# A change to a kernel

A Trainium2 kernel in raw Bass. Each change is traced through the code before it is run; then its result is given, and at the end why.

## The inputs

The reference program's inputs, by name, type and shape:

~~~text
x: float32 [16, 64, 512]
ctx_4096: float32 [16, 64, 512]
mask_BxSxS2_ff0: float32 [16, 64, 64]
g_xattn: float32 [2]
g_ffn: float32 [2]
L0_xattn_Wq: float32 [64, 64]
L0_xattn_bq: float32 [64]
L0_xattn_Wk: float32 [64, 64]
L0_xattn_bk: float32 [64]
L0_xattn_Wv: float32 [64, 64]
L0_xattn_bv: float32 [64]
L0_xattn_Wo: float32 [64, 64]
L0_xattn_bo: float32 [64]
L0_ffn_W_base: float32 [512, 512]
L0_ffn_b_base: float32 [512]
L0_ffn_W_router: float32 [8, 512]
L0_ffn_lora_A: float32 [8, 16, 512]
L0_ffn_lora_B: float32 [8, 512, 16]
L1_xattn_wq: float32 [512, 4096]
L1_xattn_wk: float32 [512, 1024]
L1_xattn_wv: float32 [512, 1024]
L1_xattn_wo: float32 [4096, 512]
L1_ffn_gate_qweight: int32 [64, 1376]
L1_ffn_gate_scales: float32 [4, 1376]
L1_ffn_gate_qzeros: int32 [4, 172]
L1_ffn_gate_g_idx: int32 [512]
L1_ffn_up_qweight: int32 [64, 1376]
L1_ffn_up_scales: float32 [4, 1376]
L1_ffn_up_qzeros: int32 [4, 172]
L1_ffn_up_g_idx: int32 [512]
L1_ffn_down_qweight: int32 [172, 512]
L1_ffn_down_scales: float32 [10, 512]
L1_ffn_down_qzeros: int32 [10, 64]
L1_ffn_down_g_idx: int32 [1376]
~~~

## The kernel

This version passes the check below. Parts that the changes do not touch are left out, as marked.

~~~python
from contextlib import ExitStack
import numpy as np
import concourse.bass as bass
from concourse import mybir
F32 = mybir.dt.float32
F32R = mybir.dt.float32r
I32 = mybir.dt.int32
U32 = mybir.dt.uint32
BF16 = mybir.dt.bfloat16
ALU = mybir.AluOpType
ACT = mybir.ActivationFunctionType
AX = mybir.AxisListType
P = 128
B, C, D = 16, 64, 512
TOK = B * C
NT = TOK // P
BT = P // C
DC = D // P
HALF = 512
NHALF = TOK // HALF
TPH = HALF // P
# ... lines 22 to 28 left out
NE, RANK = 8, 16
LORA_SCALE = 32.0 / 16.0
NQ, NKV, DK = 32, 8, 128
# ... lines 32 to 47 left out
def build_program(nc, a, out):
    with ExitStack() as top:
        def sbuf(ctx, name, shape, dt=F32):
            return ctx.enter_context(nc.sbuf_tensor(name, shape, dt))
        ps = top.enter_context(nc.psum_tensor("ps", [P, 8, 512], F32))
        x = sbuf(top, "x", [P, NT, D])
        ident = sbuf(top, "ident", [P, P])
# ... lines 55 to 60 left out
        g = dict(ps=ps, x=x, ident=ident, gate=gate, stats=stats, mv=mv, veps=veps, rstd=rstd, mhalf=mhalf)
        g["piece_landed"] = [top.enter_context(nc.semaphore(f"piece_landed{i}")) for i in range(2)]
        g["iota"] = sbuf(top, "iota", [P, NE])
# ... lines 64 to 70 left out
        with ExitStack() as first:
            g["stage"] = sbuf(first, "stage", [P, 2, 2 * D])
            shared = sbuf(first, "shared", [P, 8 * TOK])
            views = carve(shared, ("qT", GRP * TOK), ("kT", TOK), ("v", NT * DK), ("ra", 2 * HALF), ("rb", 2 * HALF))
# ... lines 75 to 78 left out
            views = carve(shared, ("wb_raw", DC * D), ("la_raw", DC * (NE * RANK + NE)), ("lb", D), ("bb", D), ("gi", INTER),
                          ("srow", INTER), ("rest", INTER), ("zq0", INTER // PACK), ("zq1", INTER // PACK))
            g["wb_raw"] = views["wb_raw"].rearrange("p (c n) -> p c n", c=DC)
            g["la_raw"] = views["la_raw"].rearrange("p (c n) -> p c n", c=DC)
# ... lines 83 to 87 left out
            for name in ("xh", "xl", "ch", "cl"):
                g[name] = sbuf(first, name, [P, DC, TOK], F32R)
            for part in ("h", "l"):
                g["wq" + part] = sbuf(first, "wq" + part, [P, DC, GRP * DK], F32R)
                g["wkv" + part] = sbuf(first, "wkv" + part, [P, 2, DC, DK], F32R)
            routed_lora(nc, a, g)
            rotary_attention(nc, a, g)
        with ExitStack() as last:
            for name in ("xh", "xl"):
                g[name] = sbuf(last, name + "4", [P, DC, TOK], F32R)
# ... lines 98 to 102 left out
def stage_view(g, kv, piece):
    buf = g["stage"][:, (5 * kv + piece) % 2, :]
    if piece == KV:
        return buf.rearrange("p (j c n) -> p j c n", j=2, c=DC)
    if piece in (Q01, Q23):
        return buf.rearrange("p (c n) -> p c n", c=DC)
    return buf.rearrange("p (h n) -> p h n", h=2)
def piece_view(g, kv, piece, part):
    if piece == KV:
        return g["wkv" + part][:, :, :, :]
    if piece in (Q01, Q23):
        half = piece - Q01
        return g["wq" + part][:, :, half * 2 * DK:(half + 1) * 2 * DK]
    half = piece - O01
    return g["wo" + part][:, kv % 2, 2 * half:2 * half + 2, :]
def load_piece(sp, a, g, kv, piece):
# ... lines 119 to 123 left out
    if piece == KV:
        for j, w in enumerate(("wk", "wv")):
# ... lines 126 to 137 left out
def high_piece(act, g, kv, piece):
    n = 5 * kv + piece
    act.wait_ge(g["piece_landed"][n % 2], landed_count(n))
    act.activation(piece_view(g, kv, piece, "h"), stage_view(g, kv, piece), ACT.Copy).then_inc(g["high_ready"], 1)
# ... lines 142 to 146 left out
def windowed_attention(nc, a, g):
    ps, x, ident, gate = g["ps"], g["x"], g["ident"], g["gate"]
    stats, mv, veps, rstd, mhalf = g["stats"], g["mv"], g["veps"], g["rstd"], g["mhalf"]
    with ExitStack() as ctx:
# ... lines 151 to 162 left out
        xn = sb("xn", [P, 2, D])
# ... lines 164 to 208 left out
        S = [ps[:, 0, :], ps[:, 1, :]]
# ... lines 210 to 218 left out
        def products(eng, i, part):
            w0 = GW * part
# ... lines 221 to 226 left out
        def _(sp):
# ... lines 228 to 231 left out
            for j, w in enumerate(("Wq", "Wk", "Wv", "Wo")):
                sp.dma_start(w4[:, j, :], a[w]).then_inc(const_landed, 16)
            for j, w in enumerate(("bq", "bk", "bv", "bo")):
# ... lines 235 to 238 left out
            sp.dma_start(ident[:, :], a["ident"]).then_inc(const_landed, 16)
# ... lines 240 to 250 left out
        def _(pool):
            pool.memset(kpad[:, :, :], 0.0).then_inc(pad_zeroed, 1)
            pool.memset(vpad[:, :, :], 0.0).then_inc(pad_zeroed, 1)
            pool.memset(mhalf[:, :], -0.5).then_inc(half_set, 1)
            pool.memset(g["srow"], 0.0).then_inc(g["cleared"], 1)
            for zq in g["zq"]:
                pool.memset(zq, 0).then_inc(g["cleared"], 1)
            pool.wait_ge(half_set, 1)
            pool.wait_ge(var_ready, 1)
            pool.tensor_tensor(rstd[:, 0:1], veps[:, 0:1], mhalf[:, 0:1], ALU.pow).then_inc(rstd_ready, 1)
            pool.wait_ge(var_ready, 2)
            pool.tensor_tensor(rstd[:, 1:NT], veps[:, 1:NT], mhalf[:, 1:NT], ALU.pow).then_inc(rstd_ready, 1)
            for s in range(NT + 1):
                if s < NT:
                    pool.wait_ge(qkv_ready, 3 * s + 2)
# ... lines 266 to 271 stand in the diff
                        pool.wait_ge(r_ready, WIN * i + 2 * w + 4)
                        if i >= 1 and w == 0:
# ... lines 274 to 282 stand in the diff
            act.dma_start(spread_f[:, :, :], a["spread"].rearrange("p (w c) -> p w c", w=WG)).then_inc(const_landed, 16)
            act.dma_start(graw[:, 0:2], a["g_xattn"].partition_broadcast(P)).then_inc(const_landed, 16)
            act.dma_start(graw[:, 2:4], a["g_ffn"].partition_broadcast(P)).then_inc(const_landed, 16)
            act.wait_ge(const_landed, 16 * (NCONST + 3))
            act.activation(gate[:, :], graw[:, :], ACT.Tanh).then_inc(gate_ready, 1)
            act.wait_ge(gate_ready, 1)
            act.activation(gbo[:, :], bias[:, 3:4], ACT.Copy, scale=gate[:, 0:1]).then_inc(gate_ready, 1)
            act.activation(spread[:, :, :], spread_f[:, :, :], ACT.Copy).then_inc(spread_ready, 1)
            act.wait_ge(pad_zeroed, 2)
            def project(i):
                act.wait_ge(qkv_done, 3 * i + 1)
                if i >= 2:
                    act.wait_ge(prod_ready, (PARTS - 1) * (i - 1))
                    act.wait_ge(last_prod_ready, i - 1)
                act.activation(q[:, i % 2, :], M, ACT.Identity, bias=bias[:, 0:1]).then_inc(qkv_ready, 1)
                act.wait_ge(qkv_done, 3 * i + 2)
                act.activation(kpad[:, i % 2, PAD_L:PAD_L + D], RING[0], ACT.Identity, bias=bias[:, 1:2])\
                   .then_inc(qkv_ready, 1)
                act.wait_ge(qkv_done, 3 * i + 3)
                if i >= 3:
                    act.wait_ge(r_ready, WIN * (i - 2))
                act.activation(vpad[:, i % 3, PAD_L:PAD_L + D], RING[1], ACT.Identity, bias=bias[:, 2:3])\
                   .then_inc(qkv_ready, 1)
            def output(i):
                act.wait_ge(out_done, i + 1)
                if i >= 1:
                    act.wait_ge(x_ready, i)
# ... lines 310 to 320 stand in the diff
                       .then_inc(exp_ready, 1)
                if s >= 2:
                    output(s - 2)
                if 1 <= s <= NT:
                    act.wait_ge(back_done, s)
                    if s >= 2:
                        act.wait_ge(spread_done, WIN * (s - 1))
                    act.activation(ath[:, :, :], T2, ACT.Copy).then_inc(ath_ready, 1)
                if s + 1 < NT:
                    project(s + 1)
                if s < NT:
                    act.wait_ge(prod_used, 4 * (s + 1))
# ... lines 333 to 338 stand in the diff
            def link(ins):
                chain[0] += 1
                ins.then_inc(dve_step, 1)
                dve.wait_ge(dve_step, chain[0])
            def statistics(i):
                dve.wait_ge(x_landed[i], 16)
                link(dve.bn_stats(stats[:, i, :], x[:, i, :]))
                link(dve.bn_aggr(mv[:, i, :], stats[:, i, :]))
            def normalise(i):
                dve.wait_ge(rstd_ready, 1 if i == 0 else 2)
                if i >= 2:
                    dve.wait_ge(qkv_done, 3 * (i - 2) + 1)
                dve.tensor_scalar(xn[:, i % 2, :], x[:, i, :], mv[:, i, 0:1], rstd[:, i:i + 1],
                                  ALU.subtract, ALU.mult).then_inc(xn_ready, 1)
            def part_of_products(i, part):
                if i >= 1:
                    dve.wait_ge(prod_used, 4 * (i - 1) + part + 1)
                products(dve, i, part).then_inc(prod_ready, 1)
# ... lines 357 to 363 left out
            for s in range(NT + 2):
# ... lines 365 to 393 left out
                if 1 <= s <= NT:
                    i = s - 1
                    for n, w in enumerate(ORDER):
# ... lines 397 to 405 left out
        def _(pe):
            pe.wait_ge(const_landed, 16 * (NCONST + 3))
            def project(i):
# ... lines 409 to 411 left out
                pe.matmul(M, w4[:, 0, :], xn[:, i % 2, :], start=True, stop=True).then_inc(qkv_done, 1)
# ... lines 413 to 417 left out
            def reduce_heads(i, part):
                if part < PARTS - 1:
                    pe.wait_ge(prod_ready, (PARTS - 1) * i + part + 1)
                else:
                    pe.wait_ge(last_prod_ready, i + 1)
                if i >= 1 and part == 0:
                    pe.wait_ge(sc_ready, i)
                for u in (2 * part, 2 * part + 1):
# ... lines 426 to 436 left out
            def scores_turned(i):
                pe.wait_ge(sc_ready, i + 1)
                for b in range(D // P):
                    for grp in range(2):
                        last = pe.transpose(T_time[:, b, grp, :], sc[:, grp, b * P:(b + 1) * P], ident[:, :])
                last.then_inc(fwd_done, 1)
            project(0)
            for s in range(NT + 2):
# ... lines 445 to 451 left out
                if s >= 1:
                    pe.wait_ge(att_ready, s)
                    for grp in range(2):
                        for b in range(D // P):
                            last = pe.transpose(T2[:, grp, b * P:(b + 1) * P],
                                                att[:, b, grp * WG:(grp + 1) * WG, :].rearrange("p w h -> p (w h)"), ident[:, :])
# ... lines 458 to 463 left out
                if s >= 1:
# ... lines 465 to 468 left out
                    for n, w in enumerate(ORDER):
# ... lines 470 to 482 left out
def norm_sems(sem, tag):
    names = ("xn_ready", "xt_done", "xh_ready", "xl_ready")
# ... lines 485 to 490 left out
    dve.wait_ge(st["sums_done"], NT)
    for i in range(NT):
        last = dve.bn_aggr(g["mv"][:, i, :], g["stats"][:, i, :])
    last.then_inc(st["aggr_done"], 1)
    dve.wait_ge(st["aggr_done"], 1)
    dve.tensor_scalar(g["veps"][:, :], g["mv"][:, :, 1], EPS, None, ALU.add).then_inc(st["var_ready"], 1)
def row_scales(pool, g, st):
    pool.wait_ge(st["var_ready"], 1)
    pool.tensor_tensor(g["rstd"][:, :], g["veps"][:, :], g["mhalf"][:, :], ALU.pow).then_inc(st["rstd_ready"], 1)
def norm_rows(dve, g, n, xn, i):
    if i >= 2:
        dve.wait_ge(n["xt_done"], i - 1)
    dve.tensor_scalar(xn[:, i % 2, :], g["x"][:, i, :], g["mv"][:, i, 0:1], g["rstd"][:, i:i + 1],
# ... lines 504 to 528 stand in the diff
        norm_high(act, g, n, banks, i)
def norm_tensor(pe, g, n, xn, banks):
    for i in range(NT):
        norm_turn(pe, g, n, xn, banks, i)
def three_passes(pe, dst, lhs, rhs, chunks, first=True, final=True):
    for c in range(chunks):
        (lh, ll), (rh, rl) = lhs(c), rhs(c)
        pe.matmul(dst, lh, rh, start=(first and c == 0), stop=False)
        pe.matmul(dst, lh, rl, start=False, stop=False)
        last = pe.matmul(dst, ll, rh, start=False, stop=(final and c == chunks - 1))
    return last
def lora_loads(sp, a, g):
    er = NE * RANK
    landed = g["lora_landed"]
# ... lines 543 to 558 left out
def scales_scalar(act, g, m, k):
    ncols = MATS[m][2]
    rows, rest, cols = g["rows"], g["rest"], slice(COL0[m], COL0[m] + ncols)
    if k == 0:
        act.wait_ge(g["scales_landed"], 48 * (m + 1))
        act.activation(rows[0:96, cols], g["srow"][0:96, 0:ncols], ACT.Copy).then_inc(g["scales_step"], 1)
    elif k == 1:
        act.wait_ge(g["rest_ready"], 2 * m + 1)
        act.activation(rows[32:64, cols], rest[32:64, 0:ncols], ACT.Copy).then_inc(g["scales_step"], 1)
        act.activation(rows[64:96, cols], rest[64:96, 0:ncols], ACT.Copy).then_inc(g["scales_step"], 1)
    else:
        act.wait_ge(g["rest_ready"], 2 * m + 2)
        act.activation(rows[64:96, cols], rest[64:96, 0:ncols], ACT.Copy).then_inc(g["parts_ready"], 1)
def scales_pool(pool, g, m, k):
    ncols = MATS[m][2]
    cols = slice(COL0[m], COL0[m] + ncols)
    before = (g["srow"] if k == 0 else g["rest"])[0:96, 0:ncols]
    pool.wait_ge(g["scales_step"], 3 * m + (1 if k == 0 else 3))
    pool.tensor_tensor(g["rest"][0:96, 0:ncols], before, g["rows"][0:96, cols], ALU.subtract).then_inc(g["rest_ready"], 1)
# ... lines 578 to 588 left out
def routed_lora(nc, a, g):
    ps, x, ident, gate = g["ps"], g["x"], g["ident"], g["gate"]
    ER = NE * RANK
    with ExitStack() as ctx:
# ... lines 593 to 596 left out
        xn = sb("b_xn", [P, 2, D])
        wbh = sb("wbh", [P, DC, D], F32R)
        wbl = sb("wbl", [P, DC, D], F32R)
        lah = sb("lah", [P, DC, ER + NE], F32R)
        lal = sb("lal", [P, DC, ER + NE], F32R)
        gb = sb("gb", [P, D])
        lgT = sb("lgT", [NE, TOK])
        hT = sb("hT", [P, TOK])
        lg = sb("lg", [P, NT, NE])
# ... lines 606 to 613 left out
        wa = sb("wa", [P, NT, NE])
        wc = sb("wc", [P, NT, NE])
        wx = sb("wx", [P, 2, ER])
        hwT = sb("hwT", [P, 2, P])
        c_raw = sb("c_raw", [P, 2, HALF])
# ... lines 619 to 627 left out
        n = norm_sems(sem, "n")
        st = stat_sems(sem)
        c_landed = [sem(f"c_landed{i}") for i in range(2)]
        ch_ready = sem("ch_ready")
        cl_ready = sem("cl_ready")
        small_done = sem("small_done")
        small_ready = sem("small_ready")
        lg_done = sem("lg_done")
        lg_ready = sem("lg_ready")
        diff_ready = sem("diff_ready")
        e2_ready = sem("e2_ready")
        wx_ready = sem("wx_ready")
        wxT_done = sem("wxT_done")
# ... lines 641 to 647 stand in the diff
        @block.sync
        def _(sp):
            cT = a["ctxT"].rearrange("(c p) t -> p c t", p=P)
            for u in range(DC * NHALF):
                c, h = u % DC, u // DC
                if u >= 2:
                    sp.wait_ge(cl_ready, u - 1)
                if u == 2:
                    load_groups(sp, a, g, 2)
                sp.dma_start(c_raw[:, u % 2, :], cT[:, c, h * HALF:(h + 1) * HALF]).then_inc(c_landed[u % 2], 16)
            load_piece(sp, a, g, 0, Q23)
            load_piece(sp, a, g, 0, O01)
        @block.gpsimd
        def _(pool):
            pool.wait_ge(g["lora_landed"], 16 * LORA_LOADS)
            pool.wait_ge(wh_ready, 1)
            pool.tensor_tensor(lal[:, :, :], la_raw[:, :, :], lah[:, :, :].bitcast(F32), ALU.subtract).then_inc(wl_ready, 1)
# ... lines 665 to 670 left out
            for u in range(DC * NHALF):
                c, h = u % DC, u // DC
                t = slice(h * HALF, (h + 1) * HALF)
                pool.wait_ge(ch_ready, u + 1)
                pool.tensor_tensor(cl[:, c, t], c_raw[:, u % 2, :], ch[:, c, t].bitcast(F32), ALU.subtract).then_inc(cl_ready, 1)
            for piece in (KV, Q01, Q23):
                low_piece(pool, g, 0, piece)
            row_scales(pool, g, st)
        @block.scalar
        def _(act):
            act.wait_ge(g["lora_landed"], 16 * LORA_LOADS)
            act.activation(lah[:, :, :], la_raw[:, :, :], ACT.Copy).then_inc(wh_ready, 1)
            norm_scalar(act, g, n, XT)
# ... lines 684 to 694 stand in the diff
                c, h = u % DC, u // DC
                act.wait_ge(c_landed[u % 2], 16 * (u // 2 + 1))
                act.activation(ch[:, c, h * HALF:(h + 1) * HALF], c_raw[:, u % 2, :], ACT.Copy).then_inc(ch_ready, 1)
            for piece in (KV, Q01, Q23):
                high_piece(act, g, 0, piece)
        @block.vector
        def _(dve):
            norm_vector(dve, g, n, xn, XT)
            chain = [0]
            def link(ins):
                chain[0] += 1
                ins.then_inc(step, 1)
                dve.wait_ge(step, chain[0])
            GROUP_STEPS = 7
            def groups_of(m, k):
                _, rows_of, ncols, groups = MATS[m]
                f, t = gf[:, 0:rows_of], neg[:, 0:rows_of]
                z = slice(96, 128)
                gi, zq = g["gi"][m % 2], g["zq"][m % 2]
                if k == 0:
                    dve.wait_ge(g["idx_landed"][m % 2], 32 * (m // 2 + 1))
                    link(dve.tensor_copy(f, gi[:, 0:rows_of]))
                elif k == 1:
                    link(dve.tensor_scalar(t, f, 0.0, float(groups), ALU.is_lt, ALU.mult))
                elif k == 2:
                    link(dve.tensor_tensor(f, f, t, ALU.add))
                elif k == 3:
                    link(dve.tensor_scalar(f, f, float(groups - 1), 0.0, ALU.min, ALU.max))
                elif k == 4:
                    dve.tensor_scalar(g["onehot"][:, ROW0[m]:ROW0[m] + rows_of], f, gnum[:, 0:1], None, ALU.is_equal)
                elif k == 5:
                    for j in range(PACK):
                        last = dve.tensor_scalar(gi[z, j:ncols:PACK], zq[z, 0:ncols // PACK], BITS * j, 15,
                                                 ALU.logical_shift_right, ALU.bitwise_and)
                    link(last)
                else:
# ... lines 731 to 739 stand in the diff
                last = dve.max(top8[:, i, :], lg[:, i, :])
            link(last)
            for i in range(NT):
                last = dve.max_index(idx[:, i, :], top8[:, i, :], lg[:, i, :])
            link(last)
            dve.tensor_tensor(dl[:, :], top8[:, :, 1], top8[:, :, 0], ALU.subtract).then_inc(diff_ready, 1)
            link(dve.tensor_copy(idxf[:, :, :], idx[:, :, :]))
            dve.wait_ge(e2_ready, 1)
            link(dve.tensor_scalar(den[:, :], e2[:, :], 1.0, None, ALU.add))
            link(dve.reciprocal(w1[:, :], den[:, :]))
            link(dve.tensor_tensor(w2[:, :], w1[:, :], e2[:, :], ALU.mult))
            for i in range(NT):
                dve.tensor_scalar(wa[:, i, :], iota[:, :], idxf[:, i, 0:1], w1[:, i:i + 1], ALU.is_equal, ALU.mult)
                last = dve.tensor_scalar(wc[:, i, :], iota[:, :], idxf[:, i, 1:2], w2[:, i:i + 1], ALU.is_equal, ALU.mult)
            link(last)
            link(dve.tensor_tensor(wa[:, :, :], wa[:, :, :], wc[:, :, :], ALU.add))
            def widen(i):
                if i >= 2:
                    dve.wait_ge(wxT_done, i - 1)
                dve.tensor_scalar(wx[:, i % 2, :].rearrange("p (e r) -> p e r", e=NE),
# ... lines 760 to 765 stand in the diff
                    widen(i + 1)
                if i < NT:
                    dve.wait_ge(wxT_done, i + 1)
                    if i >= 2:
                        dve.wait_ge(out_done, i - 1)
                    dve.tensor_tensor(hwT[:, i % 2, :], ps[:, WX, 0:P], hT[:, i * P:(i + 1) * P], ALU.mult)\
                       .then_inc(hw_ready, 1)
                if i >= 1:
                    j = i - 1
                    dve.wait_ge(out_done, i)
                    dve.wait_ge(xb_ready, i)
                    dve.scalar_tensor_tensor(x[:, j, :], ps[:, OUT[j % 4], :], gate[:, 2:3], x[:, j, :], ALU.mult, ALU.add)\
                       .then_inc(x_ready, 1)
                    dve.wait_ge(x_ready, i)
                    row_sums(dve, g, st, j)
                if i < GROUP_STEPS:
                    groups_of(2, i)
            row_variances(dve, g, st)
        @block.tensor
# ... lines 785 to 803 stand in the diff
                    pe.wait_ge(x_ready, i - 3)
                three_passes(pe, ps[:, OUT[i % 4], :], lambda c: (g["xh"][:, c, t], g["xl"][:, c, t]),
                             lambda c: (wbh[:, c, :], wbl[:, c, :]), DC, final=False)
            def experts(i):
                pe.wait_ge(wx_ready, i + 1)
# ... lines 809 to 821 stand in the diff
    ps, x, ident, gate = g["ps"], g["x"], g["ident"], g["gate"]
    wqh, wql, wkvh, wkvl = g["wqh"], g["wql"], g["wkvh"], g["wkvl"]
    SCALE = float(np.float32(1.0) / np.sqrt(np.float32(DK)))
    SLOTS = NKV * NHALF
    STEPS = SLOTS * TPH
    NROT = 1 + GRP
    with ExitStack() as ctx:
        def sb(name, shape, dt=F32):
            return ctx.enter_context(nc.sbuf_tensor(name, shape, dt))
        def sem(name):
            return ctx.enter_context(nc.semaphore("c_" + name))
        ch, cl = g["ch"], g["cl"]
        cs = sb("cs", [P, 2, C])
        mask = sb("mask", [P, NT, C])
        woh = g["woh"] = sb("woh", [P, 2, GRP, D], F32R)
        wol = g["wol"] = sb("wol", [P, 2, GRP, D], F32R)
        vT = sb("vT", [P, HALF])
# ... lines 839 to 846 left out
        xn = bd[:, :, :, :].rearrange("p b h k -> p b (h k)")
        n = norm_sems(sem, "n")
        st = stat_sems(sem)
        low_ready = g["low_ready"]
        qT, kT, v, ra, rb = (g[name] for name in ("qT", "kT", "v", "ra", "rb"))
        loaded = sem("loaded")
# ... lines 853 to 861 left out
        masked = sem("masked")
        max_ready = sem("max_ready")
        shifted = sem("shifted")
        exp_ready = sem("exp_ready")
        sum_ready = sem("sum_ready")
        rs_ready = sem("rs_ready")
        bd_ready = sem("bd_ready")
        aT_done = sem("aT_done")
        aT_ready = sem("aT_ready")
        pv_done = sem("pv_done")
        oh_ready, ol_ready = sem("oh_ready"), sem("ol_ready")
        wo_done = sem("wo_done")
        x_ready = sem("x_ready")
# ... lines 875 to 880 stand in the diff
            sp.dma_start(cs[:, :, :], a["rope"].rearrange("p (a t) -> p a t", a=2)).then_inc(loaded, 16)
            sp.dma_start(mask[:, :, :], a["mask"].rearrange("(i b) q k -> (b q) i k", b=BT)).then_inc(loaded, 16)
            load_piece(sp, a, g, 0, O23)
            for kv in range(1, NKV):
                for piece in range(5):
                    load_piece(sp, a, g, kv, piece)
        def piece_due(m):
            slot, j = m // TPH, m % TPH
            if slot // NHALF + 1 >= NKV:
                return None
            return {(0, 1): KV, (0, 2): Q01, (1, 0): Q23, (1, 1): O01, (1, 2): O23}.get((slot % NHALF, j))
        BANK_OF = (0, 0, 1, 0, 1)
        ROTARY_OF = {0: (0,), 1: (1, 2), 2: (3,), 3: (4,)}
        @block.gpsimd
        def _(pool):
            def rotary_sum(slot, p):
                r = NROT * slot + p
                h = slot % NHALF
                pool.wait_ge(rope_a, r + 1)
                if slot >= NHALF:
                    pool.wait_ge(sc_done, TPH * (slot - 1))
                dst = (kT[:, :] if p == 0 else qT[:, p - 1, :])[:, h * HALF:(h + 1) * HALF]
# ... lines 903 to 914 left out
            for m in range(STEPS):
                slot, j = m // TPH, m % TPH
# ... lines 917 to 920 left out
                if piece_due(m) is not None:
                    low_piece(pool, g, slot // NHALF + 1, piece_due(m))
            row_scales(pool, g, st)
        @block.scalar
        def _(act):
            def high_part(kv, piece):
                if piece == KV:
                    act.wait_ge(vproj_done, NHALF * kv)
                elif piece in (Q01, Q23):
                    act.wait_ge(proj_done, NROT * (NHALF * kv - 1) + 2 * (piece - Q01) + 3)
# ... lines 931 to 933 left out
            def values_out(slot):
# ... lines 935 to 937 left out
                act.activation(vT[:, :], ps[:, PROJ[1], :], ACT.Copy).then_inc(vT_ready, 1)
            def values(slot):
                h = slot % NHALF
                act.wait_ge(vtr_done, slot + 1)
                if slot >= NHALF:
                    act.wait_ge(pv_done, TPH * (slot - 1))
                act.activation(v[:, h * TPH:(h + 1) * TPH, :], ps[:, TR, :].rearrange("p (i d) -> p i d", i=TPH),
                               ACT.Copy).then_inc(v_ready, 1)
            def exps(m):
                act.wait_ge(shifted, m + 1)
                act.activation(s[:, m % 2, :, :], s[:, m % 2, :, :], ACT.Exp).then_inc(exp_ready, 1)
            def turned(m):
                act.wait_ge(aT_done, m + 1)
                if m >= 1:
                    act.wait_ge(pv_done, m)
                act.activation(aT[:, :], ps[:, TR, :], ACT.Copy).then_inc(aT_ready, 1)
            def high_out(m):
                act.wait_ge(pv_done, m + 1)
                if m >= 2:
# ... lines 957 to 966 stand in the diff
            for m in range(STEPS + 2):
                slot, j = m // TPH, m % TPH
                if m >= 2:
                    turned(m - 2)
                if m < STEPS:
                    exps(m)
                if piece_due(m) is not None:
                    high_part(slot // NHALF + 1, piece_due(m))
                if m >= 2:
                    high_out(m - 2)
                if slot + 1 < SLOTS:
                    if j == 0:
                        values_out(slot + 1)
# ... lines 980 to 982 left out
        def _(dve):
            def rotary(slot, p):
# ... lines 985 to 991 left out
                nb = HALF // C
# ... lines 993 to 997 left out
            def maximum(m):
# ... lines 999 to 1002 left out
                bank = ps[:, SCB[m % 2], :].rearrange("p (h k) -> p h k", h=GRP)
                for b in range(BT):
                    rows = slice(b * C, (b + 1) * C)
# ... lines 1006 to 1012 left out
            def sums(m):
# ... lines 1014 to 1019 left out
                    dve.wait_ge(aT_done, m - 1)
                for b in range(BT):
                    rows = slice(b * C, (b + 1) * C)
                    dve.tensor_tensor(bd[rows, m % 2, :, b * C:(b + 1) * C], s[rows, m % 2, :, :],
                                      rs[rows, m % 2, :].unsqueeze(2).broadcast_to([C, GRP, C]), ALU.mult)\
                       .then_inc(bd_ready, 1)
            def low_out(m):
                dve.wait_ge(oh_ready, m + 1)
                dve.tensor_tensor(ol[:, m % 2, :], ps[:, PV, :], oh[:, m % 2, :].bitcast(F32), ALU.subtract).then_inc(ol_ready, 1)
            def add(m):
                i = m % NT
                dve.wait_ge(wo_done, m + 1)
                dve.scalar_tensor_tensor(x[:, i, :], ps[:, WO[m % 2], :], gate[:, 1:2], x[:, i, :], ALU.mult, ALU.add)\
                   .then_inc(x_ready, 1)
# ... lines 1034 to 1047 stand in the diff
            for m in range(STEPS + 3):
                slot, j = m // TPH, m % TPH
                if m >= 3:
                    low_out(m - 3)
                if m < STEPS:
                    maximum(m)
                if slot + 1 < SLOTS:
                    rotary(slot + 1, ROTARY_OF[j][0])
                if m >= 3:
                    add(m - 3)
                if m < STEPS:
                    sums(m)
                if slot + 1 < SLOTS and j == 1:
                    rotary(slot + 1, ROTARY_OF[j][1])
            row_variances(dve, g, st)
        @block.tensor
        def _(pe):
            def project(slot, p):
                kv, h = slot // NHALF, slot % NHALF
                r = NROT * slot + p
                t = slice(h * HALF, (h + 1) * HALF)
# ... lines 1069 to 1077 left out
                if p == 0:
                    pe.wait_ge(low_ready, 5 * kv + KV + 1)
                    last = three_passes(pe, dst, lambda c: (wkvh[:, 0, c, :], wkvl[:, 0, c, :]),
                                        lambda c: (ch[:, c, t], cl[:, c, t]), DC)
                else:
                    pe.wait_ge(low_ready, 5 * kv + Q01 + (p - 1) // 2 + 1)
                    cols = slice((p - 1) * DK, p * DK)
                    last = three_passes(pe, dst, lambda c: (wqh[:, c, cols], wql[:, c, cols]),
                                        lambda c: (g["xh"][:, c, t], g["xl"][:, c, t]), DC)
                last.then_inc(proj_done, 1)
            def project_v(slot):
                h = slot % NHALF
                t = slice(h * HALF, (h + 1) * HALF)
                if slot >= 1:
                    pe.wait_ge(rope_a, NROT * slot)
                three_passes(pe, ps[:, PROJ[1], :], lambda c: (wkvh[:, 1, c, :], wkvl[:, 1, c, :]),
                             lambda c: (ch[:, c, t], cl[:, c, t]), DC).then_inc(vproj_done, 1)
            def turn_v(slot):
                pe.wait_ge(vT_ready, slot + 1)
                if slot >= 1:
                    pe.wait_ge(aT_ready, TPH * (slot - 1) + 1)
                for i in range(TPH):
                    last = pe.transpose(ps[:, TR, i * P:(i + 1) * P], vT[:, i * P:(i + 1) * P], ident[:, :])
                last.then_inc(vtr_done, 1)
            def scores(m):
                i = m % NT
                if m % TPH == 0:
                    pe.wait_ge(rope_ready, NROT * (m // TPH + 1))
                if m >= 2:
                    pe.wait_ge(masked, 2 * (m - 1))
                t = slice(i * P, (i + 1) * P)
                for h in range(GRP):
                    last = pe.matmul(ps[:, SCB[m % 2], h * P:(h + 1) * P], qT[:, h, t], kT[:, t], start=True, stop=True)
                last.then_inc(sc_done, 1)
            def turn(m):
# ... lines 1113 to 1117 left out
                elif m % TPH == 1 and m // TPH + 1 < SLOTS:
                    pe.wait_ge(v_ready, m // TPH + 2)
                for h in range(GRP):
                    last = pe.transpose(ps[:, TR, h * P:(h + 1) * P], bd[:, m % 2, h, :], ident[:, :])
                last.then_inc(aT_done, 1)
            def weighted(m):
                pe.wait_ge(aT_ready, m + 1)
                if m >= 1:
                    pe.wait_ge(ol_ready, m)
                pe.matmul(ps[:, PV, :], v[:, m % NT, :], aT[:, :], start=True, stop=True).then_inc(pv_done, 1)
            def project_out(m):
                kv = m // NT
                if m % NT == 0:
                    pe.wait_ge(low_ready, 5 * kv + O23 + 1)
                pe.wait_ge(ol_ready, m + 1)
                if m >= 2:
                    pe.wait_ge(x_ready, m - 1)
# ... lines 1135 to 1151 stand in the diff
            project(0, 4)
            pe.wait_ge(n["xl_ready"], NT)
            scores(0)
            for m in range(STEPS + 3):
                slot, j = m // TPH, m % TPH
                more = slot + 1 < SLOTS
                if 2 <= m < STEPS + 2:
                    turn(m - 2)
                if more:
                    project(slot + 1, ROTARY_OF[j][0])
                if m >= 3:
                    project_out(m - 3)
                if 2 <= m < STEPS + 2:
                    weighted(m - 2)
# ... lines 1166 to 1173 left out
def gate_up(nc, a, g):
    ps, x, ident, gate, h, wd = g["ps"], g["x"], g["ident"], g["gate"], g["h"], g["wd"]
    QR = P // PACK
    onehot, rows = g["onehot"], g["rows"]
    with ExitStack() as ctx:
# ... lines 1179 to 1182 left out
        xn = sb("d_xn", [P, 2, D])
# ... lines 1184 to 1189 left out
        th = sb("th", [P, HALF])
        sg = sb("sg", [P, HALF])
# ... lines 1192 to 1207 left out
        def packed(t, m):
            name, k, ncols, _ = MATS[m]
            q = a[name + "_qweight"]
            if m < 2:
                return [(QR, bass.AP(q.tensor, q.offset + QR * c * ncols + P * t, [[ncols, QR], [0, PACK], [1, inner(t)]]))
                        for c in range(DC)]
            r = inner(t) // PACK
            return [(r, bass.AP(q.tensor, q.offset + QR * t * ncols, [[ncols, r], [0, PACK], [1, ncols]]))]
        def load_unit(sp, u):
# ... lines 1217 to 1219 left out
            for c, (r, src) in enumerate(packed(t, m)):
# ... lines 1221 to 1228 left out
        def landed(u):
            return 16 * sum(DC if v % 3 < 2 else 1 for v in range(u % 2, u + 1, 2))
        def unit_view(buf, t, m):
            if m == 2:
                return buf[0:inner(t), :]
            return buf.rearrange("p (c n) -> p c n", c=DC)[:, :, 0:inner(t)]
# ... lines 1235 to 1245 left out
        def _(act):
            def high(t, m):
# ... lines 1248 to 1251 left out
                act.activation(unit_view(wh[:, k % 4, :], t, m), unit_view(wf[:, m, :], t, m), ACT.Copy).then_inc(wh_ready, 1)
# ... lines 1253 to 1255 left out
            for t in range(NTI):
# ... lines 1257 to 1259 left out
                for hf in range(NHALF):
# ... lines 1261 to 1266 left out
        def _(dve):
# ... lines 1268 to 1291 left out
            norm_vector(dve, g, n, xn, GU)
            unpack(2)
            for t in range(NTI):
# ... lines 1295 to 1298 left out
                for hf in range(NHALF):
# ... lines 1300 to 1302 left out
                    dve.scalar_tensor_tensor(h[0:w, t, hf * HALF:(hf + 1) * HALF], sg[0:w, :], 0.5, ps[0:w, GU[2 * hf + 1], :],
# ... lines 1304 to 1307 left out
        def _(pe):
            def zeros_and_scales(u):
# ... lines 1310 to 1312 left out
                pieces = [(ROW0[m] + c * P, P, COL0[m] + t * P, c * P, inner(t)) for c in range(DC)]
# ... lines 1314 to 1321 left out
            def products(t, hf, m):
                w, k = inner(t), 2 * t + m
                tok = slice(hf * HALF, (hf + 1) * HALF)
# ... lines 1325 to 1327 left out
                view = lambda buf: buf[:, k % 4, :].rearrange("p (c n) -> p c n", c=DC)
                three_passes(pe, ps[0:w, GU[2 * hf + m], :], lambda c: (view(wh)[:, c, 0:w], view(wl)[:, c, 0:w]),
                             lambda c: (g["xh"][:, c, tok], g["xl"][:, c, tok]), DC).then_inc(gu_done, 1)
            zeros_and_scales(0)
            zeros_and_scales(1)
            norm_tensor(pe, g, n, xn, GU)
            zeros_and_scales(2)
            pe.wait_ge(n["xl_ready"], NT)
            for t in range(NTI):
                for hf in range(NHALF):
# ... lines 1338 to 1341 left out
def down(nc, a, g, out):
    ps, x, gate, h, wd = g["ps"], g["x"], g["gate"], g["h"], g["wd"]
    with ExitStack() as ctx:
# ... lines 1345 to 1371 left out
        def _(act):
            for t in range(NTI):
# ... lines 1374 to 1376 left out
                act.activation(wdh[0:w, t % 2, :], wd[0:w, t, :], ACT.Copy).then_inc(wh_ready, 1)
                act.activation(hh[0:w, t % 2, :], h[0:w, t, :], ACT.Copy).then_inc(hh_ready, 1)
# ... lines 1379 to 1399 left out
        def _(pe):
            for t in range(NTI):
# ... lines 1402 to 1404 left out
                for i in range(NT):
                    tok = slice(i * P, (i + 1) * P)
                    last = three_passes(pe, ps[:, i, :], lambda c: (hh[0:w, t % 2, tok], hl[0:w, t % 2, tok]),
# ... lines 1408 to 1414 left out
def constants():
# ... lines 1416 to 1428 left out
    return {
        "ident": np.eye(P, dtype=f),
# ... lines 1431 to 1433 left out
        "iota": np.arange(NE, dtype=f),
# ... lines 1435 to 1442 left out
def kernel(**inputs):
# ... lines 1444 to 1448 left out
    arrays = {
# ... lines 1450 to 1452 left out
        "lora_A": i["L0_ffn_lora_A"].reshape(NE * RANK, D).T,
        "lora_B": i["L0_ffn_lora_B"].transpose(0, 2, 1).reshape(NE * RANK, D),
# ... lines 1455 to 1459 left out
    for m in ("gate", "up", "down"):
        for part in ("qweight", "scales", "qzeros", "g_idx"):
            arrays[f"{m}_{part}"] = i[f"L1_ffn_{m}_{part}"]
# ... lines 1463 to 1472 left out
~~~

## The check

Each version is built for the chip and then run in the instruction-level simulator with its race detector on. The run must end, and the outputs must be finite and agree with the reference within bounds. A version can fail by a data race, a semaphore race, a deadlock, NaN or inf, wrong values, a read of memory that it has not written, or a refusal by the build. The simulator fills memory that was never written with NaN and refuses most reads of bytes that still belong to an earlier tile.

## Change 1, to the kernel above

~~~diff
--- before.py
+++ after.py
@@ -266,6 +266,9 @@
                     if s >= 1:
                         pool.wait_ge(prod_used, 4 * s)
                     products(pool, s, PARTS - 1).then_inc(last_prod_ready, 1)
+                m, k = (s - 2) // 2, (s - 2) % 2
+                if 0 <= m < 3:
+                    scales_pool(pool, g, m, k)
                 if s >= 1:
                     i = s - 1
                     for w in range(0, WIN // 2, 2):
@@ -274,9 +277,6 @@
                             pool.wait_ge(out_done, i)
                         pool.tensor_tensor(r2[:, w:w + 2, :], r[:, w:w + 2, :], r[:, WIN // 2 + w:WIN // 2 + w + 2, :],
                                            ALU.add).then_inc(rsum_ready, 1)
-                m, k = (s - 1) // 2, (s - 1) % 2
-                if 0 <= m < 3:
-                    scales_pool(pool, g, m, k)
             row_scales(pool, g, st)
         @block.scalar
         def _(act):
@@ -310,11 +310,6 @@
                 act.activation(o[:, :], M, ACT.Identity, bias=gbo[:, 0:1], scale=gate[:, 0:1]).then_inc(o_ready, 1)
             project(0)
             for s in range(NT + 2):
-                m, k = (s - 1) // 2, (s - 1) % 2
-                if k == 0 and 1 <= m <= 3:
-                    scales_scalar(act, g, m - 1, 2)
-                if 0 <= m < 3:
-                    scales_scalar(act, g, m, k)
                 if 1 <= s <= NT:
                     act.wait_ge(shifted, s)
                     act.activation(att[:, :, :, :], att[:, :, :, :], ACT.Exp, scale=float(LHD) ** -0.5)\
@@ -333,6 +328,11 @@
                     if s >= 1:
                         act.wait_ge(fwd_done, s)
                     act.activation(sc[:, :, :], ps[:, 0:2, :], ACT.Copy).then_inc(sc_ready, 1)
+                m, k = (s - 1) // 2, (s - 1) % 2
+                if k == 0 and 1 <= m <= 3:
+                    scales_scalar(act, g, m - 1, 2)
+                if 0 <= m < 3:
+                    scales_scalar(act, g, m, k)
         @block.vector
         def _(dve):
             chain = [0]
@@ -504,25 +504,27 @@
                       ALU.subtract, ALU.mult).then_inc(n["xn_ready"], 1)
 def norm_turn(pe, g, n, xn, banks, i):
     pe.wait_ge(n["xn_ready"], i + 1)
-    if i >= 2:
-        pe.wait_ge(n["xl_ready"], i - 1)
+    if i >= len(banks):
+        pe.wait_ge(n["xl_ready"], i - len(banks) + 1)
     for c in range(DC):
-        last = pe.transpose(g["ps"][:, banks[i % 2], c * P:(c + 1) * P], xn[:, i % 2, c * P:(c + 1) * P], g["ident"][:, :])
+        last = pe.transpose(g["ps"][:, banks[i % len(banks)], c * P:(c + 1) * P], xn[:, i % 2, c * P:(c + 1) * P], g["ident"][:, :])
     last.then_inc(n["xt_done"], 1)
 def norm_high(act, g, n, banks, i):
     act.wait_ge(n["xt_done"], i + 1)
-    act.activation(g["xh"][:, :, i * P:(i + 1) * P], g["ps"][:, banks[i % 2], :].rearrange("p (c t) -> p c t", c=DC),
+    act.activation(g["xh"][:, :, i * P:(i + 1) * P], g["ps"][:, banks[i % len(banks)], :].rearrange("p (c t) -> p c t", c=DC),
                    ACT.Copy).then_inc(n["xh_ready"], 1)
 def norm_low(dve, g, n, banks, i):
     dve.wait_ge(n["xh_ready"], i + 1)
     t = slice(i * P, (i + 1) * P)
-    dve.tensor_tensor(g["xl"][:, :, t], g["ps"][:, banks[i % 2], :].rearrange("p (c t) -> p c t", c=DC),
+    dve.tensor_tensor(g["xl"][:, :, t], g["ps"][:, banks[i % len(banks)], :].rearrange("p (c t) -> p c t", c=DC),
                       g["xh"][:, :, t].bitcast(F32), ALU.subtract).then_inc(n["xl_ready"], 1)
 def norm_vector(dve, g, n, xn, banks):
     norm_rows(dve, g, n, xn, 0)
-    for i in range(1, NT):
+    norm_rows(dve, g, n, xn, 1)
+    for i in range(2, NT):
         norm_rows(dve, g, n, xn, i)
-        norm_low(dve, g, n, banks, i - 1)
+        norm_low(dve, g, n, banks, i - 2)
+    norm_low(dve, g, n, banks, NT - 2)
     norm_low(dve, g, n, banks, NT - 1)
 def norm_scalar(act, g, n, banks):
     for i in range(NT):
@@ -641,7 +643,7 @@
         hw_ready = sem("hw_ready")
         out_done = sem("out_done")
         x_ready = sem("x_ready")
-        XT = (0, 1)
+        XT = (0, 1, 6, 7)
         SMALL = (2, 3)
         LG, WX, OUT = 4, 5, (6, 7, 0, 1)
         block = ctx.enter_context(nc.Block())
@@ -684,11 +686,11 @@
             act.activation(wbh[:, :, :], wb_raw[:, :, :], ACT.Copy).then_inc(wh_ready, 1)
             act.activation(gb[:, :], bb[:, :], ACT.Copy, scale=gate[:, 2:3]).then_inc(gb_ready, 1)
             for h in range(NHALF):
-                t = slice(h * HALF, (h + 1) * HALF)
-                act.wait_ge(small_done, 2 * h + 1)
-                act.activation(lgT[:, t], ps[0:NE, SMALL[0], :], ACT.Copy).then_inc(small_ready, 1)
-                act.wait_ge(small_done, 2 * h + 2)
-                act.activation(hT[:, t], ps[:, SMALL[1], :], ACT.Copy).then_inc(small_ready, 1)
+                act.wait_ge(small_done, h + 1)
+                act.activation(lgT[:, h * HALF:(h + 1) * HALF], ps[0:NE, SMALL[h], :], ACT.Copy).then_inc(small_ready, 1)
+            for h in range(NHALF):
+                act.wait_ge(small_done, NHALF + h + 1)
+                act.activation(hT[:, h * HALF:(h + 1) * HALF], ps[:, SMALL[h], :], ACT.Copy).then_inc(small_ready, 1)
             act.wait_ge(diff_ready, 1)
             act.activation(e2[:, :], dl[:, :], ACT.Exp).then_inc(e2_ready, 1)
             for u in range(DC * NHALF):
@@ -731,9 +733,8 @@
                     dve.tensor_scalar(g["rows"][z, COL0[m]:COL0[m] + ncols], gi[z, 0:ncols], 1.0, None, ALU.add)\
                        .then_inc(g["rows_ready"], 1)
             dve.wait_ge(g["lora_landed"], 16 * LORA_LOADS)
-            for m in range(2):
-                for k in range(GROUP_STEPS):
-                    groups_of(m, k)
+            for k in range(GROUP_STEPS):
+                groups_of(0, k)
             dve.wait_ge(lg_done, 1)
             link(dve.tensor_copy(lg[:, :, :], ps[:, LG, 0:NT * NE].rearrange("p (i e) -> p i e", e=NE)))
             for i in range(NT):
@@ -760,6 +761,8 @@
                                   wa[:, i, :].unsqueeze(2).broadcast_to([P, NE, RANK]), LORA_SCALE, None, ALU.mult)\
                    .then_inc(wx_ready, 1)
             widen(0)
+            for k in range(GROUP_STEPS):
+                groups_of(1, k)
             dve.wait_ge(small_ready, 2 * NHALF)
             for i in range(NT + 1):
                 if i + 1 < NT:
@@ -785,19 +788,23 @@
         def _(pe):
             norm_tensor(pe, g, n, xn, XT)
             pe.wait_ge(wl_ready, 1)
-            for h in range(NHALF):
+            def small(part, h):
+                cols = slice(ER, ER + NE) if part == 0 else slice(0, ER)
                 t = slice(h * HALF, (h + 1) * HALF)
-                pe.wait_ge(n["xl_ready"], TPH * (h + 1))
-                for part, cols in enumerate((slice(ER, ER + NE), slice(0, ER))):
-                    if h >= 1:
-                        pe.wait_ge(small_ready, 2 * (h - 1) + part + 1)
-                    m = cols.stop - cols.start
-                    three_passes(pe, ps[0:m, SMALL[part], :], lambda c: (lah[:, c, cols], lal[:, c, cols]),
-                                 lambda c: (g["xh"][:, c, t], g["xl"][:, c, t]), DC).then_inc(small_done, 1)
-            pe.wait_ge(small_ready, 2 * NHALF - 1)
+                if part == 0:
+                    pe.wait_ge(n["xl_ready"], TPH * (h + 1))
+                else:
+                    pe.wait_ge(small_ready, h + 1)
+                three_passes(pe, ps[0:cols.stop - cols.start, SMALL[h], :], lambda c: (lah[:, c, cols], lal[:, c, cols]),
+                             lambda c: (g["xh"][:, c, t], g["xl"][:, c, t]), DC).then_inc(small_done, 1)
+            small(0, 0)
+            small(0, 1)
+            small(1, 0)
+            pe.wait_ge(small_ready, NHALF)
             for i in range(NT):
                 last = pe.transpose(ps[:, LG, NE * i:NE * i + NE], lgT[:, i * P:(i + 1) * P], ident[0:NE, 0:NE])
             last.then_inc(lg_done, 1)
+            small(1, 1)
             def base(i):
                 t = slice(i * P, (i + 1) * P)
                 if i >= 4:
@@ -809,13 +816,13 @@
                 if i >= 1:
                     pe.wait_ge(hw_ready, i)
                 pe.transpose(ps[:, WX, 0:P], wx[:, i % 2, :], ident[:, :]).then_inc(wxT_done, 1)
-                if i + 3 < NT and i >= 1:
-                    base(i + 3)
+                if i + 2 < NT:
+                    base(i + 2)
                 pe.wait_ge(hw_ready, i + 1)
                 pe.matmul(ps[:, OUT[i % 4], :], hwT[:, i % 2, :], lb[:, :], start=False, stop=True).then_inc(out_done, 1)
             pe.wait_ge(wl_ready, 2)
-            for i in range(4):
-                base(i)
+            base(0)
+            base(1)
             for i in range(NT):
                 experts(i)
 def rotary_attention(nc, a, g):
@@ -875,6 +882,7 @@
         PROJ = (0, 1)
         SCB = (2, 3)
         TR, PV, WO = 4, 5, (6, 7)
+        XT = (2, 3, 6, 7)
         block = ctx.enter_context(nc.Block())
         @block.sync
         def _(sp):
@@ -957,10 +965,10 @@
                     act.wait_ge(wo_done, m - 1)
                 act.activation(oh[:, m % 2, :], ps[:, PV, :], ACT.Copy).then_inc(oh_ready, 1)
             for i in range(TPH):
-                norm_high(act, g, n, SCB, i)
+                norm_high(act, g, n, XT, i)
             values_out(0)
             for i in range(TPH, NT):
-                norm_high(act, g, n, SCB, i)
+                norm_high(act, g, n, XT, i)
             values(0)
             high_piece(act, g, 0, O01)
             high_piece(act, g, 0, O23)
@@ -1034,14 +1042,16 @@
                 if m >= NT * (NKV - 1):
                     dve.wait_ge(x_ready, m + 1)
                     row_sums(dve, g, st, i)
-            dve.wait_ge(loaded, 32)
             norm_rows(dve, g, n, xn, 0)
-            for i in range(1, NT):
+            norm_rows(dve, g, n, xn, 1)
+            for i in range(2, NT):
                 norm_rows(dve, g, n, xn, i)
-                norm_low(dve, g, n, SCB, i - 1)
+                norm_low(dve, g, n, XT, i - 2)
                 if i == 3:
+                    dve.wait_ge(loaded, 32)
                     rotary(0, 0)
-            norm_low(dve, g, n, SCB, NT - 1)
+            norm_low(dve, g, n, XT, NT - 2)
+            norm_low(dve, g, n, XT, NT - 1)
             for p in range(1, NROT):
                 rotary(0, p)
             dve.wait_ge(bd_zeroed, 1)
@@ -1135,17 +1145,18 @@
                 three_passes(pe, ps[:, WO[m % 2], :],
                              lambda h: (oh[:, m % 2, h * P:(h + 1) * P], ol[:, m % 2, h * P:(h + 1) * P]),
                              lambda h: (woh[:, kv % 2, h, :], wol[:, kv % 2, h, :]), GRP).then_inc(wo_done, 1)
-            norm_turn(pe, g, n, xn, SCB, 0)
-            norm_turn(pe, g, n, xn, SCB, 1)
+            norm_turn(pe, g, n, xn, XT, 0)
+            norm_turn(pe, g, n, xn, XT, 1)
             project(0, 0)
-            norm_turn(pe, g, n, xn, SCB, 2)
-            norm_turn(pe, g, n, xn, SCB, 3)
+            norm_turn(pe, g, n, xn, XT, 2)
+            norm_turn(pe, g, n, xn, XT, 3)
             project_v(0)
-            norm_turn(pe, g, n, xn, SCB, 4)
-            norm_turn(pe, g, n, xn, SCB, 5)
+            norm_turn(pe, g, n, xn, XT, 4)
+            norm_turn(pe, g, n, xn, XT, 5)
+            pe.wait_ge(n["xl_ready"], TPH)
             project(0, 1)
-            norm_turn(pe, g, n, xn, SCB, 6)
-            norm_turn(pe, g, n, xn, SCB, 7)
+            norm_turn(pe, g, n, xn, XT, 6)
+            norm_turn(pe, g, n, xn, XT, 7)
             project(0, 2)
             turn_v(0)
             project(0, 3)
~~~

### Trace

1. Hunks in order.
- Pool, windowed attention: `scales_pool` moves ahead of the r sums and goes from `(s - 1)` to `(s - 2)`. It touches `srow`, `rest`, `rows`, `scales_step`, `rest_ready`.
- ACT, same block: `scales_scalar` moves from the top to the end of each trip.
- Norm helpers: banks indexed modulo `len(banks)`; `norm_low` trails `norm_rows` by two.
- `routed_lora`: `XT` becomes (0,1,6,7); the small products use `SMALL[h]`; `groups_of(1, ...)` moves after `widen(0)`; `base` runs two ahead.
- `rotary_attention`: `XT = (2, 3, 6, 7)`, an added `xl_ready` wait, and a moved `loaded` wait.

2. Scales, order. With NT = 8, Pool now runs (m,k) at s = 2+2m+k, that is s = 2..7, inside `range(NT + 1)`. ACT runs (m,0) at the end of s = 1+2m, (m,1) at 2+2m, and (m,2) at 3+2m just before (m+1,0).
For m = 0: ACT s=1 raises `scales_step` to 1. Pool s=2 waits for 1 and raises `rest_ready` to 1. ACT s=2 waits for 1 and raises `scales_step` to 3. Pool s=3 waits for 3 and raises `rest_ready` to 2. ACT s=3 waits for 2.
For m = 2, the thresholds are 7, 5, 9 and 6, and the last ACT read is at s=7, inside `range(NT + 2)`. All three parts of each matrix run once.

3. Can ACT and Pool now block each other? ACT at the end of trip s waits for Pool's scales of trip s. Ahead of that, Pool needs `qkv_ready` 3s+2, from ACT's `project(s)` in trip s-1, and `prod_used` 4s, which ACT itself already awaited in trip s-1. Pool's preceding r sums concern i = s-2. Their spread input is `ath_ready`, given by ACT in trip s-1. No printed edge needs a later ACT instruction. Placing the scales before Pool's r sums of trip s matters: those sums depend on `ath` of trip s, which ACT emits before its new wait anyway. No cycle in the printed lines.

4. Can `rest` be overwritten early? Pool (m+1,0) writes `rest` after `scales_step` 3m+4, raised by ACT (m+1,0), which is queued behind ACT (m,2), the last reader. The Trainium skill states that ScalarE's queue is strict FIFO. Pool (m,1) updates in place after `scales_step` 3m+3, raised by the last ACT copy of (m,1). The refill of `srow` is guarded by left-out SP lines; the read and count protocol they see keeps its order.

5. Norm helpers with four banks. Turn i = 4 waits `xl_ready` 1, so `norm_low(0)` has finished with bank 0; i = 7 waits 4. `norm_low` itself follows `xh_ready`, so both the ACT and DVE reads of that bank are over.
Does `xn`, still two slots, stay safe? `norm_rows(2)` waits `xt_done` 1, and `norm_rows(7)` waits 6, the turn of row 5 in slot 1.
Liveness: DVE does rows 0, 1, then rows 2, low 0, and so on to rows 7, low 5, then low 6, low 7. Turn 7 needs low 3, issued with rows 5. It closes. All eight lows occur.

6. `gate_up` passes `GU`, and `ps[0:w, GU[2 * hf + m], :]` reaches index 3, so at least four banks exist there. The banks of `zeros_and_scales` are left out. The products that use the same `GU` banks follow `pe.wait_ge(n["xl_ready"], NT)`, so no norm reader remains.

7. Small products. PE issue order is (0,0), (0,1), (1,0), (1,1), giving `small_done` 1 to 4. ACT reads lgT half 0 at 1 from bank 2 and half 1 at 2 from bank 3, then hT at 3 from bank 2 and at 4 from bank 3. Does `small(1, 0)` overwrite bank 2 too soon? It waits `small_ready` 1, the copy of bank 2; `small(1, 1)` waits 2, the copy of bank 3. The transposes into LG wait 2, so both lgT halves exist. Column slices agree: part 0 uses ER:ER+NE with 8 rows, part 1 uses 0:ER with 128. DVE's `small_ready` 4 counts both hT halves. `small(0, 1)` waits `xl_ready` 8.

8. Banks 6, 7, 0, 1 as both `XT` and `OUT`. `base(0)` writes bank 6 later on PE than `small(0, 1)`, which awaited `xl_ready` 8. So no norm read of bank 6 is left.

9. `base` two ahead. Initially 0 and 1; `experts(i)` issues `base(i + 2)` for i = 0..5, giving 2..7 once each. At i = 2, `base(4)` reuses `OUT[0]` after `x_ready` 1. DVE produces that in its trip i=1, which needs `wxT_done` 2 and `out_done` 1, both issued by `experts(1)` and `experts(0)`. At i = 5, `base(7)` waits `x_ready` 4, DVE trip 4, needing `wxT_done` 5 and `out_done` 4: available. Groups open together, i to i+2, use different banks, so a `start=True` clears no other group's bits. `wl_ready` 2 still precedes the first base.

10. `groups_of(1, ...)` after `widen(0)`. Its seven steps precede the trip loop's `groups_of(2, i)`, i = 0..6, so `gf` and `neg` are never shared out of order; its scratch steps are linked and the queue is in order. Can the delay starve anyone? ACT's `e2` depends only on `diff_ready`, given earlier. SP's `load_groups(..., 2)` has hidden waits; slot 0 belongs to m = 0, which still runs first. Even a wait for m = 1 would not cycle: DVE reaches it after `e2_ready`, issued before ACT's context loop.

11. Rotary start. Turns 4 and 5 wait only `xl_ready` 1 and 2, so the old ordering that covered `project(0, 1)`'s read of token tiles 0..3 is gone. Is it replaced? `pe.wait_ge(n["xl_ready"], TPH)` gives 4 exactly there. `project(0, 2)` and later follow it.
DVE: rows 3, low 1, then `rotary(0, 0)` on `project(0, 0)`, which PE issues after turns 0 and 1. Low 3 comes with rows 5, which needs `xt_done` 4; PE's turns 4 and 5 precede its new wait. Turn 5 needs rows 5, issued before low 3. ACT's high 3 precedes `values_out(0)`, which needs `project_v(0)`, behind turn 3 only. No cycle.
`loaded` is still awaited before the first rotary. Banks 6 and 7 pass to `WO`, and 2 and 3 to scores, only after PE's `xl_ready` NT. `xn` aliases `bd`; its zeroing wait is left out, but the turns still total eight.

12. No fault follows from the printed lines. The riskiest new access is `project(0, 1)` reading `xl` tiles 0..3 with the turns relaxed; `pe.wait_ge(n["xl_ready"], TPH)` closes it. Residual doubt lies in the left-out bank choices of `gate_up` and the SP loads. The forecast is a pass.

Verdict before the run: it passes the check (chance of passing: 87 in 100).

### Result

The version passed the check.

## Why change 1 passed

A near version failed with a data race:

~~~text
RaceCondition: Single-core race (core 0)
READ(xh) without proper synchronization with prior op WRITE(xh) which is Activation instruction #105, but this READ is only synchronized with Activation instructions through #104.
Prior Instruction I-3042 : ACT Activation wait:S[c_n_xt_done]>=4 out=[dt.float32r@xh_set+384:[[4096, 128], [1024, 4], [1, 128]]] in=[dt.float32@ps_set+3584:[[4096, 128], [1, 512]], 0, 1, 0] func=ActivationFunctionType.Copy  update:S[c_n_xh_ready]++1
[cut]
~~~

From that version to this one:

~~~diff
--- before.py
+++ after.py
@@ -1154,4 +1154,5 @@
             norm_turn(pe, g, n, xn, XT, 4)
             norm_turn(pe, g, n, xn, XT, 5)
+            pe.wait_ge(n["xl_ready"], TPH)
             project(0, 1)
             norm_turn(pe, g, n, xn, XT, 6)
~~~

The place most easily broken is `project(0, 1)`, which reads `xh` and `xl` tiles 0 to 3, columns 0 to 511. In the kernel before the change, `norm_turn` had two banks and `pe.wait_ge(n["xl_ready"], i - 1)`; turn 5 therefore waited for 4, and that bank-reuse wait also protected the projection.

With four banks turns 4 and 5 wait for only 1 and 2. Row 5 comes behind `norm_low` 2 on the vector queue, so its `xn_ready` 6 carries knowledge of ACT's copies of tiles 0 to 2, but not of tile 3. The new `pe.wait_ge(n["xl_ready"], TPH)` waits for 4. `norm_low` 3 itself waits `xh_ready` 4, so one wait orders both arrays.

The near version lacks only that line. Its message shows the write of `xh_set+384`, tile 3, with `S[c_n_xt_done]>=4`, unordered with a read of `xh`; the PE was synchronized only through #104, likely tile 2's copy. The message does not name the reader; it is likely `project(0, 1)`.

The rule, from the code and the message: within one block, a consumer on another engine needs a wait that covers its producer, whatever its bank needs. The wait causes no cycle: `norm_low` 3 follows row 5, which needs `xt_done` 4, already issued. The chip itself was not run.

The trace in hindsight. The forecast was right. Step 11 decided it: it found that turns 4 and 5 now wait for 1 and 2, and closed the gap with the added wait for 4. Step 12 names `xl` at that place; the near version's message names `xh`, which the same wait covers.

One step is false. Step 10 says "ACT's `e2` depends only on `diff_ready`"; on ACT's queue it also stands behind the hT copies, which wait `small_done` 3 and 4. Both come without the vector engine's second group pass, so no cycle follows. Step 3 says that placing the scales before Pool's r sums of trip s "matters", but its own reason, that ACT emits `ath` of trip s before its new wait, shows no need for it on that edge.

Steps 4, 6, 10 and 11 rest partly on left-out lines: the `srow` refill, the banks of `zeros_and_scales`, the waits in `load_groups`, and the zeroing of `bd`. The pass settles these for the simulator only.

To carry over. When a buffer ring is widened and its reuse waits loosen, list every later reader on that engine that relied on the old wait for its data, and check that a wait ahead of it on that engine covers the last tile it reads.
